# A change to a kernel

A Trainium2 kernel in raw Bass. Each change is traced through the code before it is run; then its result is given, and at the end why.

## The inputs

From the reference program:

~~~python
kernel_name = 'mk_flamingo_gated_d4_seqx_r8_c490f4'
~~~

The reference program's inputs, by name, type and shape:

~~~text
x: float32 [4, 256, 128]
ctx_1024: float32 [4, 256, 128]
g_xattn: float32 [4]
g_ffn: float32 [4]
L0_xattn_Wq: float32 [128, 128]
L0_xattn_bq: float32 [128]
L0_xattn_Wk: float32 [128, 128]
L0_xattn_bk: float32 [128]
L0_xattn_Wv: float32 [128, 128]
L0_xattn_bv: float32 [128]
L0_xattn_Wo: float32 [128, 128]
L0_xattn_bo: float32 [128]
L0_ffn_gate_w: float32 [8, 128]
L0_ffn_we_gate: float32 [8, 128, 128]
L0_ffn_we_up: float32 [8, 128, 128]
L0_ffn_we_down: float32 [8, 128, 128]
L0_ffn_ws_gate: float32 [256, 128]
L0_ffn_ws_up: float32 [256, 128]
L0_ffn_ws_down: float32 [128, 256]
L1_xattn_ptb_gamma: float32 [128]
L1_xattn_W_fused: float32 [128, 2176]
L1_xattn_W_attn_out: float32 [1024, 128]
L1_xattn_W_ff_out: float32 [512, 128]
L1_xattn_ca_gamma: float32 [128]
L1_xattn_ca_ctx_gamma: float32 [128]
L1_xattn_W_q: float32 [128, 1024]
L1_xattn_W_kv: float32 [128, 128]
L1_xattn_W_out: float32 [1024, 128]
L1_ffn_gate_w: float32 [16, 128]
L1_ffn_w1: float32 [16, 128, 512]
L1_ffn_w2: float32 [16, 512, 128]
L2_xattn_Wq: float32 [128, 128]
L2_xattn_bq: float32 [128]
L2_xattn_Wk: float32 [128, 128]
L2_xattn_bk: float32 [128]
L2_xattn_Wv: float32 [128, 128]
L2_xattn_bv: float32 [128]
L2_ffn_gate_w: float32 [8, 128]
L2_ffn_expert_bias: float32 [8]
L2_ffn_w_up: float32 [8, 176, 128]
L2_ffn_w_down: float32 [8, 128, 176]
L2_ffn_shared_w_up: float32 [176, 128]
L2_ffn_shared_w_down: float32 [128, 176]
L3_xattn_Wq: float32 [128, 128]
L3_xattn_bq: float32 [128]
L3_xattn_Wk: float32 [128, 128]
L3_xattn_bk: float32 [128]
L3_xattn_Wv: float32 [128, 128]
L3_xattn_bv: float32 [128]
L3_xattn_Wo: float32 [128, 128]
L3_xattn_bo: float32 [128]
L3_xattn_rel_key_table: float32 [257, 8]
L3_xattn_rel_value_table: float32 [257, 8]
L3_ffn_ln1_w: float32 [128]
L3_ffn_ln2_w: float32 [128]
L3_ffn_wqkv: float32 [192, 128]
L3_ffn_wo: float32 [128, 128]
L3_ffn_gate_w: float32 [8, 128]
L3_ffn_w13: float32 [8, 512, 128]
L3_ffn_w2: float32 [8, 128, 256]
~~~

## The kernel

This version passes the check below. Parts that the changes do not touch are left out, as marked.

~~~python
from contextlib import ExitStack
import numpy as np
import concourse.bass as bass
from concourse import mybir
F32 = mybir.dt.float32
BF16 = mybir.dt.bfloat16
U32 = mybir.dt.uint32
ALU = mybir.AluOpType
ACT = mybir.ActivationFunctionType
X = mybir.AxisListType.X
B, S, D = 4, 256, 128
N = B * S
P = 128
NT = N // P
HALF = 512
H = 16
HD = D // H
DH = 64
# ... lines 19 to 26 left out
UNITS = 8
NEG = -3.0e38
STAGES = 8
def half(i):
    return slice(HALF * i, HALF * (i + 1))
def tile(t):
    return slice(P * t, P * (t + 1))
class Counted:
    def __init__(self, sem, past):
        self.sem, self.past = sem, past
def until(eng, counted, n):
    eng.wait_ge(counted.sem, n + counted.past)
class Attention:
    def __init__(self, sems, totals, width, causal, iters, units, staged_by, projected_by):
        self.width, self.causal, self.iters, self.units = width, causal, iters, units
        self.per_group = 4 if width == HD else 1
        self.groups = units // self.per_group
        self.staged_by = staged_by
        def counted(what, per_iteration):
            c = Counted(sems[what], totals.get(what, 0))
            totals[what] = c.past + per_iteration * iters
            return c
        self.staged = counted("staged", staged_by)
# ... lines 50 to 52 left out
        self.exped = counted("exped", units)
        self.turned = [counted(f"turned{c}", self.count(c, units)) for c in range(2)]
# ... lines 55 to 63 stand in the diff
        return 1 if self.causal and self.qt(u) == 0 else 2
    def count(self, c, u):
        return sum(1 for v in range(u) if c < self.key_tiles(v))
    def ends_group(self, u):
        return u >= 0 and (u + 1) % self.per_group == 0
def wait_count(eng, sem, per, it, n):
    if isinstance(it, int):
        if per * it + n > 0:
            until(eng, sem, per * it + n)
    elif n > 0:
        until(eng, sem, it * per + n)
def build(nc, a, out):
    ctx = ExitStack()
    with ctx:
        def sb(name, shape, dt=F32):
            return ctx.enter_context(nc.sbuf_tensor(name, shape, dt))
        def sem(name):
            return ctx.enter_context(nc.semaphore(name))
        ps = ctx.enter_context(nc.psum_tensor("ps", [P, 8, HALF], F32))
# ... lines 83 to 85 left out
        h1T = sb("h1T", [P, N])
        sq = sb("sq", [P, N])
        xc = sb("xc", [P, N])
# ... lines 89 to 100 stand in the diff
        rope = sb("rope", [P, 4, S])
        gates = sb("gates", [P, 8])
        iota = sb("iota", [P, SLOTS])
# ... lines 104 to 113 stand in the diff
        WA1 = 8 * D
        w1 = sb("w1", [P, 8 * D + D + DH + 8 * D + 8 * D + D + DH + 8 * D])
        up2 = sb("up2", [P, E2, HID2], BF16)
        dn2 = sb("dn2", [P, E2, 2, D], BF16)
        arena = sb("arena", [P, 2 * E1 * FF1])
        q_all = sb("q_all", [P, N])
# ... lines 120 to 131 stand in the diff
        lg2 = sb("lg2", [P, NT, E1])
        small = sb("small", [P, 8, NT])
# ... lines 134 to 140 left out
        a_sb = prob[:, 1, :, :].rearrange("p j k -> p (j k)").rearrange("p (i n) -> p i n", i=2)
# ... lines 142 to 153 left out
        loads = {
# ... lines 155 to 166 left out
            "e1b": [(arena[:, E1 * FF1:], a["e1"][:, E1 * FF1:])],
            "w2": [(w2x[:, :, :], a["w2x"]), (w3x[:, :, :], a["w3x"])],
# ... lines 169 to 175 stand in the diff
        }
        C_BQ0, C_BQR0, C_BK0, C_BKR0, C_BO0, C_PTB, C_CA, C_CTX, C_BQ2, C_BK2, C_BQ3, C_BK3, C_BO3, C_LN1, C_LN2 = range(15)
        def col(i):
            return cols[:, i:i + 1]
# ... lines 180 to 234 left out
        def scores(pe, A, it, u):
            wait_count(pe, A.exped, A.units, it, max(0, u - 1))
            for jp in range(2):
                o = ps[:, sc_bank(u, 2 * jp), :].rearrange("p (j k) -> p j k", j=2)
                last = A.score(jp, it, u, o, A.key_tiles(u) * P)
            last.then_inc(A.scored.sem, 1)
        def turn(pe, A, it, u):
            until(pe, A.exped, it * A.units + u + 1)
            for c in range(A.key_tiles(u)):
                wait_count(pe, A.moved[c], A.count(c, A.units), it, A.count(c, u))
                for j in range(4):
                    last = nc.tensor.transpose(ps[:, 4 + c, tile(j)], prob[:, u % 2, j, tile(c)], ident[:, :])
                last.then_inc(A.turned[c].sem, 1)
        def weigh(pe, A, it, u):
# ... lines 249 to 288 stand in the diff
            else:
                for it in range(A.iters):
# ... lines 291 to 293 left out
        def attn_dve(v, A):
            def maxima(it, u):
                until(v, A.scored, it * A.units + u + 1)
                b0 = sc_bank(u, 0)
                s = ps[:, b0:b0 + 2, :].rearrange("p b (j k) -> p (b j) k", j=2)[:, :, 0:A.key_tiles(u) * P]
                nc.vector.tensor_reduce(negmax[:, u % 2, :], s, X, ALU.max, negate=True).then_inc(A.maxed.sem, 1)
            def move(it, u):
# ... lines 301 to 328 stand in the diff
            else:
                for it in range(A.iters):
# ... lines 331 to 333 left out
        def attn_act(act, A):
            def exps(it, u):
                until(act, A.maxed, it * A.units + u + 1)
# ... lines 337 to 345 stand in the diff
                    return
# ... lines 347 to 369 stand in the diff
            else:
                for it in range(A.iters):
                    A.before_act(act, it)
                    iteration(it)
                    A.after_act(act, it)
# ... lines 375 to 386 stand in the diff
            A.probT = lambda it, u, c, j: probT[:, u % 2, c, tile(j)]
# ... lines 388 to 395 stand in the diff
                                        km[32 * g:32 * g + 32, 2 * jp:2 * jp + 2, 0:nk], start=True, stop=True)
                if causal:
                    last = nc.tensor.matmul(o[:, :, nk - P:nk], identb[:, :],
                                            causalb[:, :].unsqueeze(1).broadcast_to([P, 2, P]),
                                            start=False, stop=True, skip_group_check=True)
                return last
            def stage(v, it):
                cols_ = bass.ds(it * S, S)
                nc.vector.tensor_copy(q_st[:, 0, :], q_all[:, cols_]).then_inc(A.staged.sem, 1)
# ... lines 405 to 421 stand in the diff
                src = hT if w < 2 or qk_from_h else other
                for i in range(2):
                    if w == 0:
                        wait_h(pe, i)
                    nc.tensor.matmul(ps[:, 2 * w + i, :], wt[:, w, :], src[:, half(i)], start=True, stop=True).then_inc(done, 1)
# ... lines 427 to 440 left out
        def l0_attn_pe(pe):
            norm_pe(pe, 0, 0, xT, x_ready(0))
            pe.wait_ge(ld["w0"], 16)
            rope_pe(pe, w0, 0, ctxT, norm_ready(0), q0, False)
            pe.wait_ge(k0, 4)
            for t in range(NT):
# ... lines 447 to 467 stand in the diff
                y = tmp
            nc.vector.scalar_tensor_tensor(xT[:, half(i)], y, gates[:, gate:gate + 1], xT[:, half(i)],
                                           ALU.mult, ALU.add).then_inc(x_done, 1)
        def l0_attn_dve(v):
# ... lines 472 to 478 left out
            nc.vector.tensor_copy(causalb[:, :], causal[:, :]).then_inc(made, 1)
            norm_dve(v, 0, 0, xT, hT, None)
# ... lines 481 to 492 stand in the diff
            act.wait_ge(made, 1)
# ... lines 494 to 516 left out
        def choose(v, src, e, ks):
            for t in range(NT):
                ins = nc.vector.max(top8[:, t, :], src[:, t, 0:e])
# ... lines 520 to 604 left out
        def l0_ffn_dve(v):
# ... lines 606 to 620 left out
            for i in range(2):
                v.wait_ge(M0.downed, M0.counted + len(M0.units))
                residual(v, 1, i, ps[:, i, :], 1, None, None)
        WB = 8 * P + P + DH + 8 * P
# ... lines 625 to 631 stand in the diff
                for c in range(9):
                    src = q_src if c < 8 else k_src
# ... lines 634 to 639 stand in the diff
                                            DH ** -0.5, None, ALU.mult).then_inc(A.staged.sem, 1)
# ... lines 641 to 647 left out
            def score(jp, it, u, o, nk):
                for s in range(2):
                    r = slice(DH * jp, DH * jp + DH)
                    last = nc.tensor.matmul(o[:, s, 0:nk], q_st[r, 2 * (u % 4) + s, tile(A.qt(u))], km[r, 0, 0:nk],
                                            start=True, stop=True)
                    if causal:
                        last = nc.tensor.matmul(o[:, s, nk - P:nk], identb[:, :], causalb[:, :],
# ... lines 655 to 661 stand in the diff
        A1b = wide(False, WB, hT, cT)
        v1 = [[sem(f"L1{x}_v"), sem(f"L1{x}_v_done"), sem(f"L1{x}_o")] for x in "ab"]
        y1 = sem("L1_y")
        def wide_pe(pe, A, base, v_src, s):
            for t in range(NT):
# ... lines 667 to 675 stand in the diff
                    mm = nc.tensor.matmul(ps[:, i, :], w, big[:, c, half(i)], start=(c == 0), stop=(c == 7))
# ... lines 677 to 698 left out
        def l1_attn_dve(v):
# ... lines 700 to 703 left out
            v.wait_ge(M1.downed, M1.counted + len(M1.units))
# ... lines 705 to 710 stand in the diff
                v.wait_ge(v1[0][2], i + 1)
# ... lines 712 to 717 stand in the diff
                residual(v, 2, i, ps[:, i, :], 2, None, None)
        r1 = [sem(f"R1_{x}") for x in ("logits", "shifted", "exped", "chosen", "ranked", "ready")]
        f1 = {x: sem(f"F1_{x}") for x in ("turned", "tokens", "spread", "spread_sb", "hot", "sent", "gathered",
# ... lines 721 to 836 left out
        a2 = {x: sem(f"A2_{x}") for x in ("proj", "q", "prod", "kext", "vals", "vtok", "vext", "scored", "maxed",
                                          "exped", "turned", "moved", "weighed", "mixed", "outturned")}
# ... lines 839 to 844 left out
        def l2_attn_pe(pe):
# ... lines 846 to 865 left out
            def scores(t):
                if t >= 2:
                    pe.wait_ge(a2["exped"], t - 1)
                nc.tensor.matmul(ps[:, t % 2, 0:S], q_all[:, tile(t)], k_all[:, S * (t // 2):S * (t // 2) + S],
                                 start=True, stop=True)
# ... lines 871 to 877 stand in the diff
                    scores(t + 1)
                pe.wait_ge(a2["exped"], t + 1)
                if t >= 2:
                    pe.wait_ge(a2["moved"], t - 1)
# ... lines 882 to 894 left out
        def l2_attn_act(act):
# ... lines 896 to 899 left out
            for t in range(NT):
# ... lines 901 to 903 left out
                nc.scalar.activation(prob2[:, t % 2, 0:S + 1], ps[:, t % 2, 0:S + 1], ACT.Exp, bias=negmax[:, t % 2, 0:1],
                                     accum_out=rsum[:, t % 2, 0:1]).then_inc(a2["exped"], 1)
        def l2_attn_dve(v):
# ... lines 907 to 915 left out
            for w, dst in enumerate((v_tok, v_ext)):
                for i in range(2):
                    v.wait_ge(a2["vals"], 2 * w + i + 1)
                    nc.vector.tensor_tensor(dst[:, 4 * i:4 * i + 4, :], ps[:, (6, 0)[w] + i, :].rearrange("p (t n) -> p t n", t=4),
                                            bv[:, 1:2, :].broadcast_to([P, 4, D]), ALU.add).then_inc(a2[("vtok", "vext")[w]], 1)
            v.wait_ge(a2["vtok"], 2)
            def mix(t):
# ... lines 923 to 929 stand in the diff
                nc.vector.tensor_scalar(o, o, rsum[:, t % 2, 1:2], None, ALU.mult).then_inc(a2["mixed"], 1)
            for t in range(NT):
                v.wait_ge(a2["scored"], t + 1)
                nc.vector.tensor_reduce(negmax[:, t % 2, 0:1], ps[:, t % 2, 0:S + 1], X, ALU.max, negate=True).then_inc(a2["maxed"], 1)
# ... lines 934 to 972 left out
            def spread(n):
                e, i = n // 2, n % 2
                if n >= 2:
                    pe.wait_ge(f2["scale"], n - 1)
                for t in range(4):
                    mm = nc.tensor.matmul(ps[:, 6 + n % 2, tile(t)], comb[:, 4 * i + t, e:e + 1].broadcast_to([P, P]),
                                          ident[:, :], start=True, stop=True)
                mm.then_inc(f2["up"], 1)
# ... lines 981 to 1038 left out
        def l2_ffn_dve(v):
# ... lines 1040 to 1058 left out
            for n in range(n2):
# ... lines 1060 to 1063 left out
                for c in range(2):
                    m = widths[c]
                    v.wait_ge(f2["relu"], 2 * n + c + 1)
                    nc.vector.tensor_tensor(hq[n % 2][c][0:m, :], hr[n % 2][c][0:m, :], hr[n % 2][c][0:m, :],
                                            ALU.mult).then_inc(f2["square"], 1)
            v.wait_ge(f2["summed"], n2)
# ... lines 1070 to 1076 stand in the diff
        relv = w1[:, 0:2 * S * HD].rearrange("p (c q d) -> p c q d", c=2, q=S)
# ... lines 1078 to 1084 stand in the diff
                                    km_all[32 * g:32 * g + 32, 2 * jp:2 * jp + 2, S * b:S * b + S],
                                    start=True, stop=True)
            for s in range(2):
                for c in range(2):
                    last = nc.tensor.matmul(o[:, s, tile(c)], rel[:, c, H * b + 4 * g + 2 * jp + s, :], ident[:, :],
                                            start=False, stop=True, skip_group_check=True)
# ... lines 1091 to 1098 stand in the diff
        A3x.output = lambda it, g: att[:, S * g + P * it:S * g + P * it + P]
        def rel_scores_pe(pe, it):
            pe.wait_ge(a3["spreadq"], 16 * 64 * (it + 1))
            for o in range(16):
                for c in range(2):
# ... lines 1104 to 1106 left out
                    for q8 in range(8):
                        q = 8 * o + q8
                        r = slice(32 * (q // 32), 32 * (q // 32) + HD)
                        m = P * c - (P * it + q) + S - 1
                        mm = nc.tensor.matmul(ps[:, n % 8, q8:HALF:8], relk[r, m:m + P], qd[r, :, q % 32],
# ... lines 1112 to 1117 stand in the diff
                eng.wait_ge(a3["rk"], n + 1)
                if n:
                    eng.wait_ge(a3["rk_sb"], n)
                copy(rel[:, c, :, 8 * o:8 * o + 8], ps[:, n % 8, :].rearrange("p (h q) -> p h q", q=8)).then_inc(a3["rk_sb"], 1)
        def rel_values_pe(pe, it):
# ... lines 1123 to 1129 left out
            pe.wait_ge(a3["rv_sb"], 2 * (it + 1))
            for d in range(HD):
                mm = nc.tensor.transpose(ps[:, 2, 64 * d:64 * d + 64], rv_sb[0:64, d:N:HD], ident[0:64, 0:64])
            mm.then_inc(a3["rt"], 1)
            pe.wait_ge(a3["rn"], it + 1)
# ... lines 1135 to 1140 stand in the diff
        def rel_values_dve(v, it):
            for i in range(2):
                v.wait_ge(a3["rv"], 2 * it + i + 1)
                nc.vector.tensor_copy(rv_sb[0:64, half(i)], ps[0:64, i, :]).then_inc(a3["rv_sb"], 1)
            v.wait_ge(a3["rt"], it + 1)
            until(v, A3x.inverted, 4 * (it + 1))
            for b in range(B):
                ins = nc.vector.tensor_tensor(
                    rn_sb[:, tile(b)].rearrange("p (h d) -> p h d", d=HD),
                    ps[:, 2, :].rearrange("p (d b h) -> p b h d", d=HD, b=B)[:, b, :, :],
# ... lines 1151 to 1161 stand in the diff
            norm_pe(pe, 9, 9, xT, x_ready(6))
            for w, src in enumerate((hT, ctxT)):
                for i in range(2):
                    if w == 0:
                        pe.wait_ge(n_out, 19 + i)
                    nc.tensor.matmul(ps[:, 2 * w + i, :], w3x[:, w, :], src[:, half(i)], start=True, stop=True).then_inc(a3["proj"], 1)
            pe.wait_ge(a3["q"], 2)
# ... lines 1169 to 1179 stand in the diff
                v.wait_ge(a3["proj"], 1 + i)
                nc.vector.tensor_scalar(q_all[:, half(i)], ps[:, i, :], col(C_BQ3), HD ** -0.5, ALU.add, ALU.mult).then_inc(a3["q"], 1)
            for i in range(2):
                v.wait_ge(a3["proj"], 3 + i)
                for j in range(4):
                    nc.vector.tensor_scalar(km_all[:, j, half(i)], ps[:, 2 + i, :], col(C_BK3), hmask[:, j:j + 1],
# ... lines 1186 to 1194 stand in the diff
        def l3_attn_sp(sp):
            for it in range(2):
                if it == 0:
                    sp.wait_ge(a3["q"], 2)
                else:
                    sp.wait_ge(a3["rk"], 32)
                for h in range(H):
                    for c in range(4):
                        src = q_all[HD * h:HD * h + HD, :].rearrange("p (b s) -> p b s", b=B)[:, :, P * it + 32 * c:P * it + 32 * c + 32]
# ... lines 1204 to 1211 stand in the diff
            norm_pe(pe, 10, 10, xT, x_ready(7))
            norm_pe(pe, 11, None, h1T, None)
            pe.wait_ge(ld["w3"], 16)
            rope_pe(pe, w3f[:, 0:4 * D].rearrange("p (w n) -> p w n", w=4), 0, None, norm_ready(11), s3["qk"], True)
            pe.wait_ge(s3["qk_done"], 4)
            for t in range(NT):
                mm = nc.tensor.matmul(ps[:, t // 4, (t % 4) * P:(t % 4) * P + 32], hT[:, tile(t)], w3f[:, 4 * D:4 * D + 32],
# ... lines 1219 to 1227 stand in the diff
                pe.wait_ge(ld["m3"], 16)
                pe.wait_ge(r3[3], 1)
# ... lines 1230 to 1237 left out
        def l3_ffn_dve(v):
            norm_dve(v, 10, 10, xT, h1T, None)
            norm_dve(v, 11, None, h1T, hT, col(C_LN1))
# ... lines 1241 to 1251 stand in the diff
            link(v, nc.vector.tensor_tensor(small[:, 3, :], top8[:, :, 0], top8[:, :, 1], ALU.add))
            link(v, nc.vector.reciprocal(small[:, 4, :], small[:, 3, :]))
# ... lines 1254 to 1309 left out
_TURN = [8 * (e // 8) + (e % 8 + 4) % 8 for e in range(D)]
# ... lines 1311 to 1331 left out
def kernel(**inputs):
# ... lines 1333 to 1336 left out
    zero = np.zeros(D, np.float32)
# ... lines 1338 to 1345 stand in the diff
        w["L2_xattn_bq"], w["L2_xattn_bk"], w["L3_xattn_bq"], w["L3_xattn_bk"], w["L3_xattn_bo"],
        w["L3_ffn_ln1_w"], w["L3_ffn_ln2_w"]] + [zero] * 17, 1)
# ... lines 1348 to 1364 left out
    parts = [np.stack([ff[:, HALF + P * e:HALF + P * e + P], ff[:, P * e:P * e + P],
# ... lines 1366 to 1375 left out
    sd = np.zeros((2, P, D), np.float32)
# ... lines 1377 to 1389 stand in the diff
    c["m3"] = m3.transpose(4, 0, 1, 2, 3).reshape(P, -1)
# ... lines 1391 to 1400 left out
~~~

## The check

Each version is built for the chip and then run in the instruction-level simulator with its race detector on. The run must end, and the outputs must be finite and agree with the reference within bounds. A version can fail by a data race, a semaphore race, a deadlock, NaN or inf, wrong values, a read of memory that it has not written, or a refusal by the build. The simulator fills memory that was never written with NaN and refuses most reads of bytes that still belong to an earlier tile.

## Change 1, to the kernel above

~~~diff
--- before.py
+++ after.py
@@ -55,9 +55,13 @@
         self.moved = [counted(f"moved{c}", self.count(c, units)) for c in range(2)]
         self.weighed = counted("weighed", units)
         self.inverted = counted("inverted", self.groups)
+        self.widened = counted("widened", self.groups)
+        self.spread = counted("spread", self.groups)
+        self.spread_sb = counted("spread_sb", self.groups)
         self.normed = counted("normed", self.groups)
-        self.outturned = counted("outturned", self.groups)
-        self.stored = counted("stored", self.groups)
+        outs = self.groups if width == HD else 0
+        self.outed = counted("outed", outs)
+        self.stored = counted("stored", outs)
     def qt(self, u):
         return u // 4 % 2
     def key_tiles(self, u):
@@ -89,12 +93,10 @@
         ident = sb("ident", [P, P])
         identb = sb("identb", [P, P], BF16)
         meaner = sb("meaner", [P, P])
-        before = sb("before", [P, P])
         beforeb = sb("beforeb", [P, P], BF16)
-        ones = sb("ones", [P, P])
+        ones = sb("ones", [P, 1])
         onesb = sb("onesb", [P, P], BF16)
         zerob = sb("zerob", [P, HALF], BF16)
-        causal = sb("causal", [P, P])
         causalb = sb("causalb", [P, P], BF16)
         cols = sb("cols", [P, 32])
         hmask = sb("hmask", [P, 4])
@@ -104,10 +106,10 @@
         iota_e = sb("iota_e", [P, E1])
         slot_of = sb("slot_of", [P, E1])
         eps = sb("eps", [P, 1])
-        w0 = sb("w0", [P, 6, D])
+        w0 = sb("w0", [P, 9, D])
         bv = sb("bv", [P, 3, D])
         w2x = sb("w2x", [P, 3, D])
-        w3x = sb("w3x", [P, 4, D])
+        w3x = sb("w3x", [P, 8, D])
         gw = sb("gw", [P, E0 + E1 + E2 + E3])
         ebias = sb("ebias", [P, E2])
         mA = sb("mA", [P, 48 * D])
@@ -120,12 +122,16 @@
         k_all = sb("k_all", [P, N])
         q_st = sb("q_st", [P, 8, S])
         km = sb("km", [P, 4, S])
-        v_all = sb("v_all", [P, NT, H * (HD + 1)])
+        v_all = sb("v_all", [P, NT, D])
+        v_st = sb("v_st", [P, 2, D])
         prob = sb("prob", [P, 2, 4, S])
         probT = sb("probT", [P, 2, 2, HALF])
         negmax = sb("negmax", [P, 2, 4])
         rsum = sb("rsum", [P, 4, H])
-        onorm = sb("onorm", [P, 2, 4 * DH])
+        onorm = sb("onorm", [P, HALF])
+        before, causal = onorm[:, 0:P], onorm[:, P:2 * P]
+        sums = sb("sums", [P, 4, H])
+        rspread = sq[:, :].rearrange("p (g q) -> p g q", g=2)
         big = arena[:, E1 * FF1:].rearrange("p (c t) -> p c t", c=8)
         att = xc
         lg = sb("lg", [P, NT, E1])
@@ -169,7 +175,7 @@
             "f2": [(mA[:, 0:E2 * HID2], a["up2"].rearrange("p e n -> p (e n)")),
                    (mA[:, E2 * HID2:E2 * HID2 + E2 * 2 * D], a["dn2"].rearrange("p e c n -> p (e c n)"))],
             "m3": [(mA[:, :], a["m3"])],
-            "w3": [(w0[:, :, :].rearrange("p w n -> p (w n)")[:, 0:5 * D + 32], a["w3f"])],
+            "w3": [(w0[:, :, :].rearrange("p w n -> p (w n)")[:, 0:8 * D + 32], a["w3f"])],
             "r3": [(w1[:, 0:2 * S * HD], a["relv"].rearrange("p c q d -> p (c q d)")),
                    (iota[:, 512:512 + HID2 + 2 * D], a["sh2"])]
                   + [(iota[32 * c:32 * c + HD, 0:2 * S - 1], a["relk"]) for c in range(4)],
@@ -249,40 +255,58 @@
             for c in range(A.key_tiles(u)):
                 until(pe, A.moved[c], it * A.count(c, A.units) + A.count(c, u) + 1)
             g = u // A.per_group
-            if u % A.per_group == 0:
-                wait_count(pe, A.stored, A.groups, it, max(0, g - 1))
-            w = A.width + 1
-            for j in range(4):
-                off = (u % A.per_group * 4 + A.head(j)) * w
-                for c in range(A.key_tiles(u)):
-                    last = nc.tensor.matmul(ps[:, 6 + g % 2, off:off + w], A.probT(it, u, c, j), A.value(it, u, c, j),
-                                            start=(c == 0), stop=(c == A.key_tiles(u) - 1))
+            last_c = A.key_tiles(u) - 1
+            if A.width == HD:
+                if u % 4 == 0:
+                    wait_count(pe, A.normed, A.groups, it, g)
+                for j in range(4):
+                    for c in range(last_c + 1):
+                        last = nc.tensor.matmul(ps[32 * j:32 * j + HD, 6, tile(u % 4)], A.value(it, u, c, j),
+                                                A.probT(it, u, c, j), start=(c == 0), stop=(c == last_c),
+                                                skip_group_check=True)
+            else:
+                wait_count(pe, A.normed, A.groups, it, max(0, g - 1))
+                for p in range(2):
+                    for c in range(last_c + 1):
+                        last = nc.tensor.matmul(ps[DH * p:DH * p + DH, 6 + u % 2, 0:S], A.value(it, u, c, p),
+                                                probT[:, u % 2, c, S * p:S * p + S], start=(c == 0), stop=(c == last_c),
+                                                skip_group_check=True)
             last.then_inc(A.weighed.sem, 1)
-        def out_turn(pe, A, it, g):
+        def spread(pe, A, it, g):
+            until(pe, A.widened, it * A.groups + g + 1)
+            if A.width == HD:
+                wait_count(pe, A.stored, A.groups, it, g)
+                for i in range(4):
+                    last = nc.tensor.matmul(ps[:, 7, tile(i)], A.inverse(g)[:, tile(i)], ident[:, :], start=True, stop=True)
+            else:
+                for i in range(2):
+                    last = nc.tensor.matmul(ps[:, 6 + g % 2, S + P * i:S + P * i + P], A.inverse(g)[:, tile(i)], ident[:, :],
+                                            start=True, stop=True, skip_group_check=True)
+            last.then_inc(A.spread.sem, 1)
+        def out_project(pe, A, it, g):
             until(pe, A.normed, it * A.groups + g + 1)
-            nb = 1 if A.width == HD else 2
-            for i in range(nb):
-                last = nc.tensor.transpose(ps[:, 6 + g % 2, tile(i)], onorm[:, g % 2, tile(i)], ident[:, :])
-            last.then_inc(A.outturned.sem, 1)
+            for i in range(4):
+                last = nc.tensor.matmul(ps[:, 7, 0:P], A.wo(i), onorm[:, tile(i)], start=(i == 0), stop=(i == 3))
+            last.then_inc(A.outed.sem, 1)
         def attn_pe(pe, A):
             def iteration(it):
                 A.project(pe, it)
                 if A.staged_by:
                     until(pe, A.staged, it * A.staged_by + A.staged_by)
                 scores(pe, A, it, 0)
-                for u in range(A.units):
+                for u in range(A.units + 3):
                     if u + 1 < A.units:
                         scores(pe, A, it, u + 1)
-                    turn(pe, A, it, u)
-                    if u >= 1:
+                    if u < A.units:
+                        turn(pe, A, it, u)
+                    if 1 <= u <= A.units:
                         weigh(pe, A, it, u - 1)
-                    if A.ends_group(u - 2):
-                        out_turn(pe, A, it, (u - 2) // A.per_group)
-                weigh(pe, A, it, A.units - 1)
-                for u in (A.units - 2, A.units - 1):
-                    if A.ends_group(u):
-                        out_turn(pe, A, it, u // A.per_group)
-                until(pe, A.stored, it * A.groups + A.groups)
+                        if A.ends_group(u - 1):
+                            spread(pe, A, it, (u - 1) // A.per_group)
+                    if A.width == HD and u >= 3 and A.ends_group(u - 3):
+                        out_project(pe, A, it, (u - 3) // A.per_group)
+                done = A.stored if A.width == HD else A.normed
+                until(pe, done, it * A.groups + A.groups)
             if A.loop:
                 with pe.Fori(0, A.iters) as it:
                     iteration(it)
@@ -301,28 +325,32 @@
                 until(v, A.turned[0], it * A.count(0, A.units) + A.count(0, u) + 1)
                 wait_count(v, A.weighed, A.units, it, max(0, u - 1))
                 nc.vector.tensor_copy(A.moved_to(it, u, 0), A.moved_from(0)).then_inc(A.moved[0].sem, 1)
+            def invert(it, g):
+                until(v, A.exped, it * A.units + (g + 1) * A.per_group)
+                nh = 4 * A.per_group
+                nc.vector.reciprocal(rsum[:, g % 4, 0:nh], sums[:, g % 4, 0:nh]).then_inc(A.inverted.sem, 1)
             def normalise(it, g):
-                until(v, A.weighed, it * A.units + (g + 1) * A.per_group)
-                wait_count(v, A.outturned, A.groups, it, max(0, g - 1))
-                nh = 4 * A.per_group
-                o = ps[:, 6 + g % 2, 0:nh * (A.width + 1)].rearrange("p (h w) -> p h w", h=nh)
-                nc.vector.reciprocal(rsum[:, A.rslot(g), 0:nh], o[:, :, A.width]).then_inc(A.inverted.sem, 1)
-                until(v, A.inverted, it * A.groups + g + 1)
-                nc.vector.tensor_tensor(
-                    onorm[:, g % 2, 0:nh * A.width].rearrange("p (h w) -> p h w", h=nh), o[:, :, 0:A.width],
-                    rsum[:, A.rslot(g), 0:nh].unsqueeze(2).broadcast_to([P, nh, A.width]), ALU.mult).then_inc(A.normed.sem, 1)
+                until(v, A.spread_sb, it * A.groups + g + 1)
+                if A.width == HD:
+                    wait_count(v, A.outed, A.groups, it, g)
+                    until(v, A.weighed, it * A.units + (g + 1) * 4)
+                    ins = nc.vector.tensor_tensor(onorm[:, :], ps[:, 6, :], rspread[:, g % 2, :], ALU.mult)
+                else:
+                    until(v, A.weighed, it * A.units + g + 1)
+                    ins = nc.vector.tensor_tensor(A.output(it, g), ps[:, 6 + g % 2, 0:S].rearrange("p (c q) -> p c q", c=2),
+                                                  rspread[:, g % 2, 0:S].rearrange("p (c q) -> p c q", c=2), ALU.mult)
+                ins.then_inc(A.normed.sem, 1)
             def iteration(it):
                 A.stage(v, it)
-                for u in range(A.units):
-                    maxima(it, u)
-                    if u >= 1:
+                for u in range(A.units + 2):
+                    if u < A.units:
+                        maxima(it, u)
+                    if 1 <= u <= A.units:
                         move(it, u - 1)
+                        if A.ends_group(u - 1):
+                            invert(it, (u - 1) // A.per_group)
                     if A.ends_group(u - 2):
                         normalise(it, (u - 2) // A.per_group)
-                move(it, A.units - 1)
-                for u in (A.units - 2, A.units - 1):
-                    if A.ends_group(u):
-                        normalise(it, u // A.per_group)
             if A.loop:
                 with v.Fori(0, A.iters) as it:
                     iteration(it)
@@ -337,9 +365,12 @@
                 for c in range(2):
                     wait_count(act, A.turned[c], A.count(c, A.units), it, A.count(c, max(0, u - 1)))
                 n = A.key_tiles(u) * P
+                g, at = u // A.per_group, 4 * (u % A.per_group)
                 for j in range(4):
                     s = ps[:, sc_bank(u, j), :].rearrange("p (j k) -> p j k", j=2)[:, j % 2, 0:n]
-                    last = nc.scalar.activation(prob[:, u % 2, j, 0:n], s, ACT.Exp, bias=negmax[:, u % 2, j:j + 1])
+                    h = at + A.head(j)
+                    last = nc.scalar.activation(prob[:, u % 2, j, 0:n], s, ACT.Exp, bias=negmax[:, u % 2, j:j + 1],
+                                                accum_out=sums[:, g % 4, h:h + 1])
                 last.then_inc(A.exped.sem, 1)
             def move(it, u):
                 if A.key_tiles(u) < 2:
@@ -347,23 +378,33 @@
                 until(act, A.turned[1], it * A.count(1, A.units) + A.count(1, u) + 1)
                 wait_count(act, A.weighed, A.units, it, max(0, u - 1))
                 nc.scalar.copy(A.moved_to(it, u, 1), A.moved_from(1)).then_inc(A.moved[1].sem, 1)
+            def widen(it, g):
+                until(act, A.inverted, it * A.groups + g + 1)
+                wait_count(act, A.spread, A.groups, it, max(0, g - 1))
+                nh, w = (H, 32) if A.width == HD else (4, DH)
+                nc.scalar.copy(A.inverse(g).rearrange("p (h w) -> p h w", w=w),
+                               rsum[:, g % 4, 0:nh].unsqueeze(2).broadcast_to([P, nh, w])).then_inc(A.widened.sem, 1)
+            def spread_move(it, g):
+                until(act, A.spread, it * A.groups + g + 1)
+                wait_count(act, A.normed, A.groups, it, max(0, g - 1))
+                src, n = (ps[:, 7, :], HALF) if A.width == HD else (ps[:, 6 + g % 2, S:2 * S], S)
+                nc.scalar.copy(rspread[:, g % 2, 0:n], src).then_inc(A.spread_sb.sem, 1)
             def store(it, g):
-                until(act, A.outturned, it * A.groups + g + 1)
-                nb = 1 if A.width == HD else 2
-                nc.scalar.copy(A.output(it, g), ps[:, 6 + g % 2, 0:nb * P] if nb == 1 else
-                               ps[:, 6 + g % 2, 0:nb * P].rearrange("p (b t) -> p b t", b=nb)).then_inc(A.stored.sem, 1)
+                until(act, A.outed, it * A.groups + g + 1)
+                nc.scalar.copy(A.output(it, g), ps[:, 7, 0:P]).then_inc(A.stored.sem, 1)
             def iteration(it):
                 A.stage_act(act, it)
-                for u in range(A.units):
-                    exps(it, u)
-                    if u >= 1:
+                for u in range(A.units + 4):
+                    if u < A.units:
+                        exps(it, u)
+                    if 1 <= u <= A.units:
                         move(it, u - 1)
-                    if A.ends_group(u - 3):
-                        store(it, (u - 3) // A.per_group)
-                move(it, A.units - 1)
-                for u in (A.units - 3, A.units - 2, A.units - 1):
-                    if A.ends_group(u):
-                        store(it, u // A.per_group)
+                        if A.ends_group(u - 1):
+                            widen(it, (u - 1) // A.per_group)
+                    if A.ends_group(u - 2):
+                        spread_move(it, (u - 2) // A.per_group)
+                    if A.width == HD and A.ends_group(u - 4):
+                        store(it, (u - 4) // A.per_group)
             if A.loop:
                 with act.Fori(0, A.iters) as it:
                     iteration(it)
@@ -375,12 +416,13 @@
         def nothing(*_):
             pass
         attn_sems = {x: sem(f"attn_{x}") for x in ("staged", "projected", "scored", "maxed", "exped", "turned0", "turned1",
-                                                   "moved0", "moved1", "weighed", "inverted", "normed", "outturned", "stored")}
+                                                   "moved0", "moved1", "weighed", "inverted", "widened", "spread", "spread_sb",
+                                                   "normed", "outed", "stored")}
         attn_totals = {}
         def attention(width, causal, iters, units, staged_by, projected_by, loop):
             A = Attention(attn_sems, attn_totals, width, causal, iters, units, staged_by, projected_by)
             A.loop = loop
-            A.rslot = lambda g: g % 2
+            A.inverse = lambda g: km[:, 2 * (g % 2):2 * (g % 2) + 2, :].rearrange("p a s -> p (a s)")
             A.head = lambda j: j
             A.project = A.stage = A.stage_act = nothing
             A.before_pe = A.after_pe = A.before_dve = A.after_dve = A.before_act = A.after_act = nothing
@@ -388,8 +430,8 @@
             A.moved_to = lambda it, u, c: probT[:, u % 2, c, :]
             A.moved_from = lambda c: ps[:, 4 + c, :]
             return A
-        def narrow(causal, value):
-            A = attention(HD, causal, B, UNITS, 5, 0, True)
+        def narrow(causal, value, wo):
+            A = attention(HD, causal, B, UNITS, 6, 0, True)
             def score(jp, it, u, o, nk):
                 g = u % 4
                 last = nc.tensor.matmul(o[:, :, 0:nk], q_st[32 * g:32 * g + 32, 0, tile(A.qt(u))],
@@ -405,17 +447,21 @@
                 for j in range(4):
                     nc.vector.tensor_scalar(km[:, j, :], k_all[:, cols_], hmask[:, j:j + 1], None,
                                             ALU.mult).then_inc(A.staged.sem, 1)
-            A.score, A.stage, A.value = score, stage, value
+                nc.vector.tensor_copy(v_st[:, :, :], v_all[:, bass.ds(it * 2, 2), :]).then_inc(A.staged.sem, 1)
+            A.score, A.stage, A.value, A.wo = score, stage, value, wo
+            A.inverse = lambda g: q_st[:, 2 + 2 * (g % 2):4 + 2 * (g % 2), :].rearrange("p a s -> p (a s)")
             A.output = lambda it, g: att[:, bass.ds(it * S + g * P, P)]
             return A
         def value_narrow(it, u, c, j):
             h = 4 * (u % 4) + j
-            return v_all[:, bass.ds(it * 2 + c, 1), h * (HD + 1):(h + 1) * (HD + 1)]
+            return v_st[:, c, h * HD:(h + 1) * HD]
         def value_grouped(it, u, c, j):
             h = u % 4
-            return v_all[:, bass.ds(it * 2 + c, 1), h * (HD + 1):(h + 1) * (HD + 1)]
-        A0 = narrow(False, value_narrow)
-        q0, k0, v0, o0 = sem("L0_qk"), sem("L0_qk_done"), sem("L0_v"), sem("L0_o")
+            return v_st[:, c, h * HD:(h + 1) * HD]
+        A0 = narrow(False, value_narrow, lambda i: w0[:, 5 + i, :])
+        def clear_bank(v):
+            nc.vector.memset(ps[:, 6, :], 0.0)
+        q0, k0, v0 = sem("L0_qk"), sem("L0_qk_done"), sem("L0_v")
         v0d, t0 = sem("L0_v_done"), sem("L0_t")
         def rope_pe(pe, wt, first, other, wait_h, done, qk_from_h):
             for w in range(4):
@@ -447,21 +493,16 @@
                 mm = nc.tensor.matmul(ps[:, t // 4, tile(t % 4)], ctxT[:, tile(t)], w0[:, 4, :], start=True, stop=True)
             mm.then_inc(v0, 1)
             attn_pe(pe, A0)
-            for i in range(2):
-                until(pe, A0.stored, 8)
-                nc.tensor.matmul(ps[:, i, :], w0[:, 5, :], att[:, half(i)], start=True, stop=True).then_inc(o0, 1)
         def values_dve(v, layer, done, vd, heads, width):
-            nc.vector.memset(v_all[:, :, 0:heads * (width + 1)], 1.0).then_inc(vd, 1)
-            v.wait_ge(vd, 1)
             v.wait_ge(done, 1)
-            for t in range(NT):
-                o = v_all[:, t, 0:heads * (width + 1)].rearrange("p (h w) -> p h w", h=heads)[:, :, 0:width]
-                s = ps[:, t // 4, (t % 4) * P:(t % 4) * P + heads * width].rearrange("p (h w) -> p h w", h=heads)
+            n = heads * width
+            for i in range(2):
+                o = v_all[:, 4 * i:4 * i + 4, 0:n]
+                src = ps[:, i, :].rearrange("p (t n) -> p t n", t=4)[:, :, 0:n]
                 if layer is None:
-                    nc.vector.tensor_copy(o, s).then_inc(vd, 1)
+                    nc.vector.tensor_copy(o, src).then_inc(vd, 1)
                 else:
-                    nc.vector.tensor_tensor(o, s, bv[:, layer, 0:heads * width].rearrange("p (h w) -> p h w", h=heads),
-                                            ALU.add).then_inc(vd, 1)
+                    nc.vector.tensor_tensor(o, src, bv[:, layer:layer + 1, 0:n].broadcast_to([P, 4, n]), ALU.add).then_inc(vd, 1)
         def residual(v, k, i, y, gate, bias, tmp):
             if bias is not None:
                 link(v, nc.vector.tensor_scalar(tmp, y, bias, None, ALU.add))
@@ -481,12 +522,13 @@
             rope_dve(v, q0, k0, [col(C_BQ0), col(C_BQR0), col(C_BK0), col(C_BKR0)], t0)
             v.wait_ge(k0, 4)
             values_dve(v, 0, v0, v0d, H, HD)
-            v.wait_ge(v0d, 1 + NT)
+            v.wait_ge(v0d, 2)
+            clear_bank(v)
             attn_dve(v, A0)
             v.wait_ge(gated, 1)
             for i in range(2):
-                v.wait_ge(o0, i + 1)
-                residual(v, 0, i, ps[:, i, :], 0, col(C_BO0), a_sb[:, i, :])
+                until(v, A0.stored, 2 * B)
+                residual(v, 0, i, att[:, half(i)], 0, col(C_BO0), a_sb[:, i, :])
         def l0_attn_act(act):
             act.wait_ge(ld["c"], 16 * len(loads["c"]))
             nc.scalar.activation(gates[:, :], gates[:, :], ACT.Tanh).then_inc(gated, 1)
@@ -625,7 +667,7 @@
         M1 = Mlp(20, 30 * D, 4, 1, False)
         cT = k_all
         def wide(causal, base, q_src, k_src):
-            A = attention(DH, causal, B, UNITS, 5, 9, True)
+            A = attention(DH, causal, B, UNITS, 6, 9, True)
             A.head = lambda j: j // 2 + 2 * (j % 2)
             def project(pe, it):
                 cols_ = bass.ds(it * S, S)
@@ -634,6 +676,7 @@
                     nc.tensor.matmul(ps[:, c // 2, (c % 2) * S:(c % 2 + 1) * S], w1[:, base + P * c:base + P * c + P],
                                      src[:, cols_], start=True, stop=True).then_inc(A.projected.sem, 1)
             def stage(v, it):
+                nc.vector.tensor_copy(v_st[:, :, 0:DH], v_all[:, bass.ds(it * 2, 2), 0:DH]).then_inc(A.staged.sem, 1)
                 for c in range(0, 4, 2):
                     until(v, A.projected, it * 9 + c + 2)
                     nc.vector.tensor_scalar(q_st[:, c:c + 2, :].rearrange("p c s -> p (c s)"), ps[:, c // 2, :],
@@ -655,7 +698,8 @@
                                                 start=False, stop=True, skip_group_check=True)
                 return last
             A.project, A.stage, A.stage_act, A.score = project, stage, stage_act, score
-            A.value = lambda it, u, c, j: v_all[:, bass.ds(it * 2 + c, 1), 0:DH + 1]
+            A.value = lambda it, u, c, p: v_st[:, c, 0:DH]
+            A.inverse = lambda g: km[:, 1 + g % 2, :]
             A.output = lambda it, u: big[:, 2 * (u % 4):2 * (u % 4) + 2, bass.ds(it * S + A.qt(u) * P, P)]
             return A
         A1a = wide(True, 0, hT, hT)
@@ -667,9 +711,9 @@
                 mm = nc.tensor.matmul(ps[:, t // 4, (t % 4) * P:(t % 4) * P + DH], v_src[:, tile(t)],
                                       w1[:, base + 9 * P:base + 9 * P + DH], start=True, stop=True)
             mm.then_inc(s[0], 1)
-            pe.wait_ge(s[1], 1 + NT)
+            pe.wait_ge(s[1], 2)
             attn_pe(pe, A)
-            until(pe, A.stored, A.groups * B)
+            until(pe, A.normed, A.groups * B)
             for i in range(2):
                 for c in range(8):
                     w = w1[:, base + 9 * P + DH + P * c:base + 9 * P + DH + P * c + P]
@@ -705,6 +749,7 @@
             for i in range(2):
                 nc.vector.tensor_tensor(h1T[:, half(i)], h1T[:, half(i)], ps[:, i, :], ALU.add).then_inc(y1, 1)
             values_dve(v, None, v1[0][0], v1[0][1], 1, DH)
+            v.wait_ge(v1[0][1], 2)
             attn_dve(v, A1a)
             v.wait_ge(y1, 2)
             for i in range(2):
@@ -712,6 +757,7 @@
                 nc.vector.tensor_tensor(h1T[:, half(i)], h1T[:, half(i)], ps[:, i, :], ALU.add).then_inc(y1, 1)
             norm_dve(v, 5, 5, h1T, hT, col(C_CA))
             values_dve(v, None, v1[1][0], v1[1][1], 1, DH)
+            v.wait_ge(v1[1][1], 2)
             attn_dve(v, A1b)
             for i in range(2):
                 v.wait_ge(v1[1][2], i + 1)
@@ -871,7 +917,7 @@
                 nc.tensor.matmul(ps[:, t % 2, S:S + 1], prod[:, tile(t)], ones[:, 0:1], start=True, stop=True).then_inc(a2["scored"], 1)
             def out_turn(t):
                 pe.wait_ge(a2["mixed"], t + 1)
-                nc.tensor.transpose(ps[:, 6 + t // 4, tile(t % 4)], onorm[:, t % 2, 0:P], ident[:, :]).then_inc(a2["outturned"], 1)
+                nc.tensor.transpose(ps[:, 6 + t // 4, tile(t % 4)], onorm[:, tile(t % 2)], ident[:, :]).then_inc(a2["outturned"], 1)
             scores(0)
             for t in range(NT):
                 if t + 1 < NT:
@@ -923,7 +969,7 @@
                 v.wait_ge(a2["weighed"], t + 1)
                 if t >= 2:
                     v.wait_ge(a2["outturned"], t - 1)
-                o = onorm[:, t % 2, 0:P]
+                o = onorm[:, tile(t % 2)]
                 link(v, nc.vector.reciprocal(rsum[:, t % 2, 1:2], rsum[:, t % 2, 0:1]))
                 link(v, nc.vector.scalar_tensor_tensor(o, v_tok[:, t, :], prob2[:, t % 2, S:S + 1], ps[:, 4 + t % 2, 0:D],
                                                        ALU.mult, ALU.add))
@@ -1070,7 +1116,7 @@
             for i in range(2):
                 residual(v, 5, i, ps[:, i, :], 5, None, None)
         a3 = {x: sem(f"A3_{x}") for x in ("proj", "q", "v", "v_done", "km", "spreadq", "rk", "rk_sb", "rv", "rv_sb",
-                                          "rt", "rn", "ro", "att", "o")}
+                                          "rt", "rn", "ro", "rf", "att", "o", "cleared")}
         rel = arena[:, :].rearrange("p (c h q) -> p c h q", c=2, h=B * H)
         qd = q_st[:, :, :].rearrange("p c s -> p (c s)").rearrange("p (h q) -> p h q", q=32)
         relk = iota[:, 0:2 * S - 1]
@@ -1078,7 +1124,6 @@
         km_all = mA[:, 0:4 * N].rearrange("p (j n) -> p j n", j=4)
         rv1 = w1[:, 4096:4480]
         A3x = attention(HD, False, 2, 16, 0, 0, False)
-        A3x.rslot = lambda g: g
         def score3(jp, it, u, o, nk):
             b, g = u // 4, u % 4
             last = nc.tensor.matmul(o, q_all[32 * g:32 * g + 32, S * b + P * it:S * b + P * it + P],
@@ -1091,8 +1136,8 @@
             return last
         def value3(it, u, c, j):
             h = 4 * (u % 4) + j
-            return v_all[:, 2 * (u // 4) + c, h * (HD + 1):(h + 1) * (HD + 1)]
-        A3x.score, A3x.value = score3, value3
+            return v_all[:, 2 * (u // 4) + c, h * HD:(h + 1) * HD]
+        A3x.score, A3x.value, A3x.wo = score3, value3, lambda i: w3x[:, 4 + i, :]
         A3x.probT = lambda it, u, c, j: rel[:, c, 4 * u + j, :]
         A3x.moved_to = lambda it, u, c: rel[:, c, 4 * u:4 * u + 4, :]
         A3x.moved_from = lambda c: ps[:, 4 + c, :].rearrange("p (j q) -> p j q", j=4)
@@ -1112,6 +1157,7 @@
                                               start=True, stop=True)
                     mm.then_inc(a3["rk"], 1)
             pe.wait_ge(a3["rk_sb"], 32 * (it + 1))
+            pe.wait_ge(a3["cleared"], it + 1)
         def rel_scores_move(eng, copy, it, c):
             for o in range(16):
                 n = 32 * it + 2 * o + c
@@ -1135,6 +1181,8 @@
             for b in range(B):
                 mm = nc.tensor.transpose(ps[:, 3, tile(b)], rn_sb[:, tile(b)], ident[:, :])
             mm.then_inc(a3["ro"], 1)
+            pe.wait_ge(a3["rf"], it + 1)
+            nc.tensor.matmul(ps[:, 4, :], w3x[:, 3, :], rn_sb[:, :], start=True, stop=True).then_inc(a3["o"], 1)
             pe.wait_ge(a3["att"], it + 1)
         rv_sb = h1T
         rn_sb = sq[:, 0:HALF]
@@ -1151,11 +1199,17 @@
                     rsum[:, b, :].unsqueeze(2).broadcast_to([P, H, HD]), ALU.mult)
             ins.then_inc(a3["rn"], 1)
             v.wait_ge(a3["ro"], it + 1)
+            nc.vector.tensor_copy(rn_sb[:, :], ps[:, 3, :]).then_inc(a3["rf"], 1)
+            v.wait_ge(a3["o"], it + 1)
             until(v, A3x.stored, 4 * (it + 1))
             o = att[:, :].rearrange("p (b s) -> p b s", b=B)[:, :, tile(it)]
-            nc.vector.tensor_tensor(o, o, ps[:, 3, :].rearrange("p (b s) -> p b s", b=B), ALU.add).then_inc(a3["att"], 1)
+            nc.vector.tensor_tensor(o, o, ps[:, 4, :].rearrange("p (b s) -> p b s", b=B), ALU.add).then_inc(a3["att"], 1)
         A3x.before_pe, A3x.after_pe = rel_scores_pe, rel_values_pe
-        A3x.before_dve = lambda v, it: rel_scores_move(v, nc.vector.tensor_copy, it, 0)
+        def before_dve3(v, it):
+            rel_scores_move(v, nc.vector.tensor_copy, it, 0)
+            v.wait_ge(a3["rk_sb"], 32 * (it + 1))
+            nc.vector.memset(ps[:, 6, :], 0.0).then_inc(a3["cleared"], 1)
+        A3x.before_dve = before_dve3
         A3x.before_act = lambda act, it: rel_scores_move(act, nc.scalar.copy, it, 1)
         A3x.after_dve = rel_values_dve
         def l3_attn_pe(pe):
@@ -1169,11 +1223,9 @@
             for t in range(NT):
                 mm = nc.tensor.matmul(ps[:, t // 4, tile(t % 4)], ctxT[:, tile(t)], w3x[:, 2, :], start=True, stop=True)
             mm.then_inc(a3["v"], 1)
-            pe.wait_ge(a3["v_done"], 1 + NT)
+            pe.wait_ge(a3["v_done"], 2)
             pe.wait_ge(a3["km"], 8)
             attn_pe(pe, A3x)
-            for i in range(2):
-                nc.tensor.matmul(ps[:, i, :], w3x[:, 3, :], att[:, half(i)], start=True, stop=True).then_inc(a3["o"], 1)
         def l3_attn_dve(v):
             norm_dve(v, 9, 9, xT, hT, None)
             for i in range(2):
@@ -1186,9 +1238,9 @@
                                             ALU.add, ALU.mult).then_inc(a3["km"], 1)
             values_dve(v, 2, a3["v"], a3["v_done"], H, HD)
             attn_dve(v, A3x)
-            for i in range(2):
-                v.wait_ge(a3["o"], i + 1)
-                residual(v, 6, i, ps[:, i, :], 6, col(C_BO3), a_sb[:, i, :])
+            v.wait_ge(a3["att"], 2)
+            for i in range(2):
+                residual(v, 6, i, att[:, half(i)], 6, col(C_BO3), a_sb[:, i, :])
         def l3_attn_act(act):
             norm_act(act, 9, 9, xT, None)
             attn_act(act, A3x)
@@ -1204,8 +1256,8 @@
                         dst = qd[32 * c:32 * c + HD, h:B * H:H, :]
                         sp.dma_start(dst, src).then_inc(a3["spreadq"], 16)
         w3f = w0[:, :, :].rearrange("p w n -> p (w n)")
-        A3f = narrow(True, value_grouped)
-        s3 = {x: sem(f"F3_{x}") for x in ("qk", "qk_done", "t", "v", "v_done", "o", "x2")}
+        A3f = narrow(True, value_grouped, lambda i: w3f[:, 4 * D + 32 + i * D:5 * D + 32 + i * D])
+        s3 = {x: sem(f"F3_{x}") for x in ("qk", "qk_done", "t", "v", "v_done", "x2")}
         r3 = [sem(f"R3_{x}") for x in ("logits", "shifted", "exped", "ready")]
         M3 = Mlp(28, 0, E3, 2, True)
         def l3_ffn_pe(pe):
@@ -1219,9 +1271,6 @@
                                       start=True, stop=True)
             mm.then_inc(s3["v"], 1)
             attn_pe(pe, A3f)
-            for i in range(2):
-                until(pe, A3f.stored, 8)
-                nc.tensor.matmul(ps[:, i, :], w3f[:, 4 * D + 32:5 * D + 32], att[:, half(i)], start=True, stop=True).then_inc(s3["o"], 1)
             norm_pe(pe, 12, None, h1T, None)
             logits_pe(pe, 12, E0 + E1 + E2, E3, r3[0])
             def first(pe):
@@ -1241,11 +1290,12 @@
             rope_dve(v, s3["qk"], s3["qk_done"], [0.0, 0.0, 0.0, 0.0], s3["t"])
             v.wait_ge(s3["qk_done"], 4)
             values_dve(v, None, s3["v"], s3["v_done"], 4, HD)
-            v.wait_ge(s3["v_done"], 1 + NT)
+            v.wait_ge(s3["v_done"], 2)
+            clear_bank(v)
             attn_dve(v, A3f)
             for i in range(2):
-                v.wait_ge(s3["o"], i + 1)
-                nc.vector.tensor_tensor(h1T[:, half(i)], h1T[:, half(i)], ps[:, i, :], ALU.add).then_inc(s3["x2"], 1)
+                until(v, A3f.stored, 2 * B)
+                nc.vector.tensor_tensor(h1T[:, half(i)], h1T[:, half(i)], att[:, half(i)], ALU.add).then_inc(s3["x2"], 1)
             norm_dve(v, 12, None, h1T, hT, col(C_LN2))
             softmax_dve(v, E3, r3[0], r3[1], r3[2])
             choose(v, lg, E3, 2)
@@ -1338,8 +1388,13 @@
     c["xT"] = w["x"].reshape(N, D).T
     c["ctxT"] = w["ctx_1024"].reshape(N, D).T
     c["gates"] = np.stack([w["g_xattn"], w["g_ffn"]], 1).reshape(1, 8)
+    def quadrants(wo):
+        parts = np.zeros((4, 4, 32, D), np.float32)
+        parts[:, :, :HD] = wo.reshape(4, 4, HD, D)
+        return list(parts.reshape(4, P, D))
     p = w["L0_xattn_Wq"], w["L0_xattn_Wk"]
-    c["w0"] = np.stack([p[0].T, p[0][_TURN].T, p[1].T, p[1][_TURN].T, w["L0_xattn_Wv"].T, w["L0_xattn_Wo"].T], 1)
+    c["w0"] = np.stack([p[0].T, p[0][_TURN].T, p[1].T, p[1][_TURN].T, w["L0_xattn_Wv"].T]
+                       + quadrants(w["L0_xattn_Wo"].T), 1)
     c["cols"] = np.stack([
         w["L0_xattn_bq"], w["L0_xattn_bq"][_TURN], w["L0_xattn_bk"], w["L0_xattn_bk"][_TURN], w["L0_xattn_bo"],
         w["L1_xattn_ptb_gamma"], w["L1_xattn_ca_gamma"], w["L1_xattn_ca_ctx_gamma"],
@@ -1377,13 +1432,14 @@
     sd[0] = w["L2_ffn_shared_w_down"].T[:P]
     sd[1, :HID2B] = w["L2_ffn_shared_w_down"].T[P:]
     c["sh2"] = np.concatenate([w["L2_ffn_shared_w_up"].T, sd[0], sd[1]], 1)
-    c["w3x"] = np.stack([w["L3_xattn_Wq"], w["L3_xattn_Wk"], w["L3_xattn_Wv"], w["L3_xattn_Wo"]], 1)
+    c["w3x"] = np.stack([w["L3_xattn_Wq"], w["L3_xattn_Wk"], w["L3_xattn_Wv"], w["L3_xattn_Wo"]]
+                        + quadrants(w["L3_xattn_Wo"]), 1)
     c["relk"] = w["L3_xattn_rel_key_table"][_REL_ROWS].T
     c["relv"] = w["L3_xattn_rel_value_table"][_REL_IDS].transpose(1, 0, 2, 3)
     f = w["L3_ffn_wqkv"]
     q, k, v = f[:D], f[D:D + 32], f[D + 32:]
     kx = k.reshape(4, 1, HD, D).repeat(4, 1).reshape(D, D)
-    c["w3f"] = np.concatenate([q.T, q[_TURN].T, kx.T, kx[_TURN].T, v.T, w["L3_ffn_wo"].T], 1)
+    c["w3f"] = np.concatenate([q.T, q[_TURN].T, kx.T, kx[_TURN].T, v.T] + quadrants(w["L3_ffn_wo"].T), 1)
     w13, w2 = w["L3_ffn_w13"], w["L3_ffn_w2"]
     m3 = np.stack([np.stack([w13[:, P * j:P * j + P], w13[:, 256 + P * j:256 + P * j + P], w2[:, :, P * j:P * j + P]], 1)
                    for j in range(2)], 1)
~~~

### Trace

1. The hunks, in order.
   - `Attention`: counters `widened`, `spread`, `spread_sb`, `outed`; `outturned` goes; `outed` and `stored` are 0 per iteration when wide.
   - Buffers: `before`, `causal` become views of `onorm`; `ones` [P,1]; `w0` 9 slots, `w3x` 8; `v_all` loses its ones column; new `v_st`, `sums`; `rspread` views `sq`.
   - PE: `weigh` now emits transposed output in bank 6 (narrow) or 6/7 (wide); `spread` and `out_project` are new, on bank 7 when narrow.
   - DVE: `invert`, and a new `normalise`. ACT: `accum_out`, `widen`, `spread_move`, `store`.
   - Staging counts 5 to 6; `values_dve` posts 2; `clear_bank`; the A3x changes (`rf`, `cleared`, bank 4); host weights by `quadrants`.

2. Layout, narrow. `weigh` puts unit u, head j in `ps[32*j:32*j+HD, 6, tile(u % 4)]`. Lanes 32j+8 to 32j+31 are never written by `weigh`. Does `normalise` read them as NaN? It reads `ps[:, 6, :]` whole. `clear_bank(v)` zeroes bank 6 before A0 and A3f, and `before_dve3` does so for each A3x iteration. By the Trainium skill's PSUM page, `first_mm` clears bits, not data, so the zeros survive. Bank 7 after `spread` is full: `inverse(g)` is 16 x 32 columns, and four matmuls give 4 x 128. Zero times a finite reciprocal is zero.

3. Ordering of the clear. In L0 the memset has no increment. PE's first bank 6 write follows its wait on `staged` 6, posted by later DVE instructions on a strict FIFO engine. Earlier rope readers of bank 6 finish before `v.wait_ge(k0, 4)`. In A3x, DVE waits `rk_sb` 32(it+1), so all copies out of the eight banks are over, and PE waits `cleared` it+1.

4. Staging counts. Narrow: one `q_st`, four `km`, one `v_st` make 6. Wide: old 5 plus `v_st` make 6. The `v_st` copy reads `v_all` on the same engine: `v0d` 2, `v1[x][1]` 2 and `s3["v_done"]` 2 are each waited. A3x reads `v_all` directly after PE's `v_done` 2. Can `v_st` be overwritten while PE reads? DVE passed `normalise` of the last group, which waited for all weighed units.

5. Narrow schedule, 8 units. PE: spread(0) at u=4, weigh(4) at u=5 behind `normed` 1, out_project(0) at u=6, spread(1) at u=8 behind `stored` 1, out_project(1) at u=10, the last of 11 trips. DVE: invert(0) at u=4, normalise at 5 and 9 of 10 trips. ACT: widen(0) at 4, spread_move at 5 and 9, store at 7 and 11 of 12. Does weigh(4) close a cycle? normalise(0) needs `spread_sb` 1, which needs PE's u=4 spread and ACT exps(5), which needs maxima(5), from scores(6th) issued at PE u=4. All precede PE's u=5 weigh. spread(1) needs store(0) at ACT u=7, which needs out_project(0) at PE u=6. No cycle.

6. Wide schedule. weigh(u) at PE step u+1 waits `normed` u-1; normalise(u-2) runs at DVE step u, after ACT's spread_move(u-2) at step u, fed by PE step u-1. This advances. Counts reach 8 per iteration and the final `until(pe, A.normed, A.groups * B)` is 32.

7. First groups of a later iteration: `wait_count` with register `it` and n=0 waits for nothing. Is bank 6, `onorm`, `rspread` or `inverse` then free? PE ends each iteration on `stored` (narrow) or `normed` (wide), so bank 6 and 7 are drained. normalise(it+1,0) follows `spread_sb`, hence a PE spread behind out_project(it,1), so `onorm` is read. widen follows `inverted`, posted by DVE after its last normalise, so the older spreads are read.

8. Bank conflicts. Narrow bank 7: spread is read by ACT before `normed`, then out_project writes; the next spread waits `stored`. Wide bank 6+g%2: ACT reads columns S onward, and only after `spread_sb` does DVE read columns 0:S; PE returns after `normed`. The second i of `spread` uses start on disjoint, already complete columns.

9. `sums` and `rsum`, slot g%4. exps of group g+4 waits `maxed`, posted after invert(g) in DVE order. invert(g+4) waits `exped`, posted by ACT after widen(g). In A3x four groups use four slots, and `rel_values_dve` reads `rsum[:, b, :]` after `inverted` 4(it+1).

10. Head order. Wide scores give j=2jp+s local head 2s+jp, equal to `j // 2 + 2 * (j % 2)`. weigh writes partitions 64jp, columns (s,q); `inverse` tile s holds heads 2s, 2s+1 at 64jp; `big` chunk 2(u%4)+s agrees. Narrow: `quadrants` reshapes to unit i, head j, row d at partition 32j+d, matching head 4i+j. `w0` has 5+4 slots; `w3f` is 4D+32+4D, which fits 1152 columns and the offset 4D+32+iD.

11. A3x tail. rn_sb is `sq[:, 0:HALF]`, which is also `rspread` slot 0. DVE writes it after its own last read. PE transposes, posts `ro`; DVE copies bank 3 over it, posts `rf`; PE projects into bank 4, posts `o`; DVE adds after `stored`. The next spread_move follows a PE spread behind that matmul. Adding two projected parts is linear, and bias comes once in `residual`.

12. Space. Per partition: `w0` +1536, `w3x` +2048, `v_st` +1024, `sums` +256, less 512, 508, 512 and 512: +2820 bytes. The total cannot be formed. Operands: output starts 0, 32, 64, 96 are column tiles the skill's TensorE page allows; DVE takes one PSUM input; nothing on GpSimd touches PSUM.

13. Old names. `before`, `causal`, `ones` and `o0` may be used on omitted lines, of which nothing is claimed. The printed `causalb` copy precedes DVE's first `onorm` write on the same engine, and printed `ones[:, 0:1]` fits.

14. Weighing. No printed fault remains. The riskiest access is `normalise` reading all 128 lanes of bank 6, closed by the memsets and `pe.wait_ge(a3["cleared"], it + 1)`. Residual doubt is space and omitted uses; the forecast is a pass.

Verdict before the run: it passes the check (chance of passing: 77 in 100).

### Result

The version deadlocked.

~~~text
DeadlockException: Deadlock detected!
simulate(): machine quiescent with 41 timeline(s) still parked — deadlock:
  core 0 I-5377: parked on SemWait { wait: SyncWait { sync_type: semaphore, id: 126, ant_name: Some("attn_scored"), wait_mode: sem_ge_reg, wait_value: None, wait_reg: Some("DVE_tmp_5374") }, receive_overhead_ns: 7 }
  core 0 I-7404: parked on SemWait { wait: SyncWait { sync_type: semaphore, id: 136, ant_name: Some("attn_spread"), wait_mode: sem_ge_reg, wait_value: None, wait_reg: Some("Activation_tmp_7401") }, receive_overhead_ns: 4 }
  core 0 I-80: parked on SemWait { wait: SyncWait { sync_type: semaphore, id: 120, ant_name: Some("x_done"), wait_mode: sem_ge_imm, wait_value: Some(6), wait_reg: None }, receive_overhead_ns: 0 }
  core 0 I-823: parked on SemWait { wait: SyncWait { sync_type: semaphore, id: 124, ant_name: Some("attn_staged"), wait_mode: sem_ge_reg, wait_value: None, wait_reg: Some("PE_tmp_820") }, receive_overhead_ns: 29 }
[cut]
~~~

## Trying a fix

In the message PE waits on `attn_staged`, DVE on `attn_scored` and ACT on `attn_spread`. The change made ACT's loop `for u in range(A.units + 4)`, but `ends_group` has no upper bound. With wide attention `per_group` is 1 and `units` 8, so u=10 passes `ends_group(8)`: `spread_move(it, 8)` waits for 9 spreads past the iteration's base, while PE gives 8. PE then needs the next iteration's `staged`, which likely rests on `stage_act` behind ACT's wait; DVE needs PE's scores. Step 6 missed these extra trips. The repair must stop `spread_move` after the last group while keeping the trips that narrow `store` uses. Narrow u-2 reaches 9 (17 in A3x), short of the next group ends 11 and 19; DVE's bound, PE's `spread` and both HD-only calls are sound.

~~~diff
--- before.py
+++ after.py
@@ -402,5 +402,5 @@
                         if A.ends_group(u - 1):
                             widen(it, (u - 1) // A.per_group)
-                    if A.ends_group(u - 2):
+                    if u < A.units + 2 and A.ends_group(u - 2):
                         spread_move(it, (u - 2) // A.per_group)
                     if A.width == HD and A.ends_group(u - 4):
~~~

Wide attention now makes `spread_move` calls 0 to 7, one for each PE `spread`, and ACT can enter the next iteration. Narrow attention and A3x keep all their calls, and `store` still runs at its old steps. No buffer or semaphore total changes. The risk is a second fault in A1b or layer 3 that the deadlock hid, such as a race over `sq` or an omitted consumer of `onorm`; the printed chains look ordered, so a pass is likely. Chance of passing: 82 in 100.

The patched version passed the check.

The run confirms that the deadlock is gone and that no second fault shows under this check; the patched version was not run on a chip. The patch cures the fault and adds no order: it drops only calls for groups that do not exist, so no overlap and no part of the change is given up. An upper bound inside `ends_group` would be another place to mend. That `stage_act` holds back `staged` remains a guess at left-out lines.

## Why change 1 failed

The rule comes from the code: a wait needs its increments, so each stage of a pipelined loop has to stop at the last real group. Before the change ACT's main loop ran `for u in range(A.units)`, and its tail named the units `A.units - 3` to `A.units - 1`, so `ends_group` was never asked about a unit past the last. A chip would hang too (not run).

The trace in hindsight. Step 6 went wrong: "This advances. Counts reach 8 per iteration". That counts the posts to `normed`, which DVE makes, but ACT's waits in the wide schedule were not run to the last trip. Step 5 did run ACT's 12 trips, but only for the narrow case, where the tail happens to be harmless. The same loop was taken to stay inside the groups when `per_group` is 1.

The printed code showed otherwise: `def ends_group(self, u)` tests only `u >= 0` and the remainder.

The neighbours differ: PE's spread sits under `if 1 <= u <= A.units`, DVE's loop ends at `A.units + 2`, and `store` has the `A.width == HD` test. Step 14's "No printed fault remains" falls with step 6.

To carry over. When one software-pipelined loop replaces a loop plus tail and serves several group sizes, run its last trips for each size on each engine. Check that every guarded stage stops at the last real group, above all where the guard tests only a remainder.
